# A change to a kernel

A Trainium2 kernel in Tile for eight cores. Each change is traced through the code before it is run; then its result is given, and at the end why.

## The inputs

From the reference program:

~~~python
kernel_name = 'mk_decoder_preln_d1_seqx_r4_80fc40'
~~~

The reference program's inputs, by name, type and shape, before any split over the cores:

~~~text
x: bfloat16 [8, 256, 512]
ctx_512: bfloat16 [8, 256, 128]
L0_attn_Wq: bfloat16 [512, 512]
L0_attn_Wkv: bfloat16 [512, 256]
L0_attn_Wo: bfloat16 [512, 512]
L0_attn_bo: bfloat16 [512]
L0_ffn_gate_w: bfloat16 [32, 512]
L0_ffn_gate_bias: bfloat16 [32]
L0_ffn_w1: bfloat16 [32, 512, 256]
L0_ffn_w2: bfloat16 [32, 256, 512]
L0_ffn_w3: bfloat16 [32, 512, 256]
L0_ffn_shared_gate: bfloat16 [512, 512]
L0_ffn_shared_up: bfloat16 [512, 512]
L0_ffn_shared_down: bfloat16 [512, 512]
~~~

## The kernel

This version passes the check below. Parts that the changes do not touch are left out, as marked.

~~~python
from contextlib import ExitStack
import ml_dtypes
import numpy as np
import concourse.bass as bass
from concourse import mybir
from concourse.libnrt import ArmIdentity
from concourse.replica_groups import crosses_d2d, dma_engine_bitmask_d2d
F32 = mybir.dt.float32
F16 = mybir.dt.float16
BF = mybir.dt.bfloat16
I32 = mybir.dt.int32
AF = mybir.ActivationFunctionType
ALU = mybir.AluOpType
AX = mybir.AxisListType
ET = mybir.EngineType
ALL8 = [list(range(8))]
MESH = ("core_a", "core_b", "hbm")
EPS = 1e-5
WARM = 40
UN = [(0, 0), (0, 1), (1, 0), (1, 1)]
PREV = {3: (0, 0), 5: (0, 1), 7: (0, 2), 9: (0, 3), 11: (1, 0), 13: (1, 1), 15: (1, 2)}
def input_shard_spec():
    return {
        "x": (MESH, None, None),
        "ctx_512": (MESH, None, None),
        "L0_ffn_w1": (MESH, None, None),
        "L0_ffn_w2": (MESH, None, None),
        "L0_ffn_w3": (MESH, None, None),
    }
# ... lines 30 to 42 left out
def _const16():
# ... lines 44 to 46 left out
    iota256 = np.tile(np.concatenate([p, 1024 + p])[None, :], (128, 1))
    c = np.arange(16)[None, :]
    tok = p[:, None] + 128 * (c // 2) + 1024 * (c % 2) - 2047
    iota16 = np.tile(np.arange(16)[None, :], (128, 1))
    iota8 = np.tile(np.arange(8)[None, :] - 64, (128, 1))
# ... lines 52 to 62 left out
def kernel(tc, ins, outs):
# ... lines 64 to 68 left out
    cf_np = np.concatenate([np.eye(128), np.tile(1e-30 * np.arange(1, 33)[None, :], (128, 1))], 1).astype(np.float32)
# ... lines 70 to 73 left out
    dxa = nc.dram_tensor("x3_all", [2, 8, 128, 512], F16)
    dx = [dxa[0], dxa[1]]
    with tc.sbuf_pool(name="sb", bufs=1) as sb, tc.sbuf_pool(name="wk", bufs=2) as wk, \
            tc.psum_pool(name="ps", bufs=1) as ps, tc.manual_schedule(engines={ET.PE}):
        ncnt = [0]
        def S(shape, dt, name, pool=sb, **kw):
            return pool.tile(shape, dt, name=name, **kw)
        def P1(dt=F32, shape=None):
            ncnt[0] += 1
            return ps.tile(shape or [128, 512], dt, name=f"s1_{ncnt[0]}", tag="s1", bufs=4)
        def P2(dt=F32, shape=None):
            ncnt[0] += 1
            return ps.tile(shape or [128, 2, 512], dt, name=f"s2_{ncnt[0]}", tag="s2", bufs=2)
        mm = nc.tensor.matmul
        V, A, G = nc.vector, nc.scalar, nc.gpsimd
        x_sb = S([128, 2, 512], BF, "x_sb")
        for a, eng in enumerate((nc.sync, nc.scalar)):
# ... lines 91 to 94 left out
        wkv = S([128, 4, 256], BF, "wkv")
        nc.sync.dma_start(out=wkv[:], in_=ins["L0_attn_Wkv"][:, :].rearrange("(k p) n -> p k n", p=128))
        wq = S([128, 4, 512], BF, "wq", tag="t4a")
# ... lines 98 to 117 left out
        toff = S([128, 1], F32, "toff")
        nc.sync.dma_start(out=toff[:], in_=off_d[bass.ds(pid, 1), :].squeeze(0).partition_broadcast(128))
        wsg = S([128, 4, 512], BF, "wsg")
        wsu = S([128, 4, 512], BF, "wsu")
# ... lines 122 to 130 left out
        def cc(i):
            return c16[:, offs[i][0]:offs[i][1]]
        id16, tri, iota256, tokid, iota16, iota8, rsel, bdiag, dsel = [cc(i) for i in range(9)]
        idf = cf[:, 0:128]
# ... lines 135 to 145 left out
        def rstd_of(var, n, name):
            ve = S([128, n], F32, name + "_ve")
            V.tensor_scalar(out=ve[:], in0=var, scalar1=EPS, scalar2=None, op0=ALU.add)
            r = S([128, n], F32, name + "_r")
            G.tensor_tensor(out=r[:], in0=ve[:], in1=neghalf[:, 0:n], op=ALU.pow)
            return r
        def warm(n):
            w = P1()
            for _ in range(n):
                mm(w[:, 0:128], lhsT=one16[:], rhs=one16[:], start=True, stop=True)
        LV = slice(64, 256)
        lo, hi = slice(0, 64), slice(64, 128)
        main = ExitStack()
        main.enter_context(tc.manual_schedule(engines={ET.DVE, ET.Activation}))
        xn = S([128, 2, 512], F16, "xn", tag="t2b")
        xT = S([128, 4, 256], F16, "xT", tag="t2a")
        kT = S([128, 4, 256], F16, "kT", tag="t2e")
        qT = S([128, 4, 256], F16, "qT", tag="t2d")
# ... lines 164 to 169 left out
            V.bn_aggr(out=mv1[:, a, :], in_=st1[:, a, :])
            r1.append(rstd_of(mv1[:, a, 1:2], 1, f"ln1{a}"))
        wkr = S([128, 4, 4, 4, 32], BF, "wkr", tag="t4b")
        A.copy(out=wkr[:], in_=wkv[:, :, 0:128].rearrange("p k (g d) -> p k g d", d=32).unsqueeze(3).to_broadcast([128, 4, 4, 4, 32]))
        sab = S([128, 2], F32, "sab")
        for a in range(2):
            V.tensor_scalar(out=xn[:, a, :], in0=x_sb[:, a, :], scalar1=mv1[:, a, 0:1], scalar2=r1[a][:, 0:1],
                            op0=ALU.subtract, op1=ALU.mult)
            tp = P1(F16, [128, 4, 128])
            for k in range(4):
                nc.tensor.transpose(tp[:, k, :], xn[:, a, k * 128:(k + 1) * 128], id16e[:])
            warm(6)
            if a == 0:
                A.copy(out=xT[:, :, 0:128], in_=tp[:])
            else:
                V.tensor_copy(out=xT[:, :, 128:256], in_=tp[:])
            junk = S([128, 512], BF, "junk", wk)
            A.activation(out=junk[:], in_=xn[:, a, :], func=AF.Abs, accum_out=sab[:, a:a + 1])
        esb = S([128, 2], F32, "esb")
        A.activation(out=esb[:], in_=sab[:], func=AF.Exp, scale=-1.0)
        kps = P2(F32, [128, 4, 256])
        for g in range(4):
            for k in range(4):
                mm(kps[:, g, 0:192], lhsT=wkr[:, k, g].rearrange("p r d -> p (r d)"), rhs=xT[:, k, LV], start=k == 0, stop=k == 3)
        V.tensor_scalar(out=esb[:], in0=esb[:], scalar1=1.0, scalar2=float(32 ** 0.5), op0=ALU.add, op1=ALU.mult)
        qr = S([128, 2], F32, "qr")
        V.reciprocal(out=qr[:], in_=esb[:])
        bcq = P1(F32, [128, 256])
        bc2 = S([128, 1, 256], F32, "bc2")
        qps = P2(F32, [128, 4, 256])
        for g in range(4):
            for k in range(4):
                mm(qps[:, g, 0:192], lhsT=wq[:, k, g * 128:(g + 1) * 128], rhs=xT[:, k, LV], start=k == 0, stop=k == 3)
            if g == 0:
                for a in range(2):
                    mm(bcq[:, a * 128:(a + 1) * 128], lhsT=qr[:, a:a + 1].to_broadcast([128, 128]), rhs=idf, start=True, stop=True)
        V.tensor_copy(out=bc2[:, 0, :], in_=bcq[:])
        vps = P1(F32, [128, 2, 128])
        for a in range(2):
            for k in range(4):
                mm(vps[:, a, :], lhsT=xT[:, k, a * 128:(a + 1) * 128], rhs=wkv[:, k, 128:256], start=k == 0, stop=k == 3)
        A.copy(out=kT[:, :, 0:128], in_=kps[:, :, 64:192])
        A.copy(out=kT[:, :, 128:256], in_=kps[:, :, 0:128])
        for hf in range(2):
            V.tensor_tensor(out=qT[:, 2 * hf:2 * hf + 2, LV], in0=qps[:, 2 * hf:2 * hf + 2, 0:192],
                            in1=bc2[:, :, LV].to_broadcast([128, 2, 192]), op=ALU.mult)
        on = S([128, 2, 512], F16, "on", tag="t2b")
        rec1 = S([128, 2, 16], F32, "rec1")
# ... lines 218 to 221 left out
        G.tensor_copy(out=vc[:, :, :, 0:16], in_=ctx[:].rearrange("p a (g d) -> p a g d", d=16))
        pts = {}
        def sa_unit(gp, jp):
            t = P2()
            for jj in range(2):
                j = 2 * jp + jj
                rr = slice(32 * j, 32 * j + 32)
                for gl in range(2):
                    g = 2 * gp + gl
                    for s in range(3):
                        c0 = (gl * 3 + s) * 64
                        mm(t[:, jj, c0:c0 + 64], lhsT=kT[rr, g, 64 * s:64 * s + 128], rhs=qT[rr, g, 64 * (s + 1):64 * (s + 2)],
                           start=True, stop=True)
            pe = S([128, 2, 2, 3, 64], F16, f"pe{gp}{jp}")
            A.activation(out=pe[:].rearrange("p a b c d -> p a (b c d)"), in_=t[:, :, 0:384], func=AF.Exp)
            pts[gp, jp] = pe
        def sa_mask(gp, jp):
            pe = pts[gp, jp]
            V.tensor_tensor(out=pe[:], in0=pe[:], in1=ali[:, gp, jp], op=ALU.mult)
        tks = {}
        def ctx_keys(h):
            tk = tks[h] = P1(BF, [128, 4, 256])
            for gg in range(4):
                g = 4 * h + gg
                for kc in range(2):
                    nc.tensor.transpose(tk[:, gg, kc * 128:(kc + 1) * 128], ctxr[:, kc, g].rearrange("p r d -> p (r d)"), idb[:])
        x1 = S([128, 2, 512], F32, "x1")
        hl = S([128, 2, 32, 2, 16], F16, "hl", tag="t4d")
        q2T = S([128, 2, 8, 128], F16, "q2T")
        oT = S([128, 2, 4, 128], F16, "oT", tag="t2c")
        qn = S([128, 2, 512], F32, "qn", tag="t4e")
        avo = {}
        def av(a, gp):
            o = avo[a, gp] = P1(F32, [128, 8, 33])
            for gl in range(2):
                g = 2 * gp + gl
                if a == 0:
                    for c in range(2):
                        mm(o[0:64, gl * 4:gl * 4 + 4, :], lhsT=one16[:, 0:64],
                           rhs=va[:, c, g, :].unsqueeze(1).to_broadcast([128, 4, 33]), start=c == 0, stop=c == 1)
                for j in range(4):
                    pe = pts[gp, j // 2]
                    for s, pp in (((0, hi),), ((1, lo), (2, hi)))[a]:
                        mm(o[pp, gl * 4 + j, :], lhsT=pe[:, j % 2, gl, s, :], rhs=va[:, s + 1, g, :], start=True, stop=True)
        def av_out(a, gp):
            o = avo[a, gp]
            r = rec1[:, a, gp * 8:gp * 8 + 8]
            V.reciprocal(out=r, in_=o[:, :, 32])
            V.tensor_tensor(out=on[:, a, gp * 256:(gp + 1) * 256].rearrange("p (h d) -> p h d", d=32),
                            in0=o[:, :, 0:32], in1=r.unsqueeze(2).to_broadcast([128, 8, 32]), op=ALU.mult)
        wps, q2ps = {}, {}
        def proj_x(a):
            wp = wps[a] = P1()
            mm(wp[:], lhsT=idb[:], rhs=x_sb[:, a, :], start=True, stop=False)
            mm(wp[:], lhsT=one16[:], rhs=bo[:], start=False, stop=False)
        def proj_t(a):
            tp = P1(F16, [128, 4, 128])
            for k in range(4):
                nc.tensor.transpose(tp[:, k, :], on[:, a, k * 128:(k + 1) * 128], id16e[:])
            V.tensor_copy(out=oT[:, a], in_=tp[:])
        def proj_w(a):
            for k in range(4):
                mm(wps[a][:], lhsT=oT[:, a, k, :], rhs=wo[:, k, :], start=False, stop=k == 3)
        r2s, mv2 = {}, S([128, 2, 2], F32, "mv2")
        def ln2_stats(a):
            wp = wps[a]
            st = S([128, 6], F32, f"st2{a}")
            V.bn_stats(out=st[:], in_=wp[:])
            A.copy(out=x1[:, a, :], in_=wp[:])
            V.bn_aggr(out=mv2[:, a, :], in_=st[:])
            r2s[a] = rstd_of(mv2[:, a, 1:2], 1, f"ln2{a}")
        def ln2_q(a, h):
            cs = slice(256 * h, 256 * h + 256)
            hs = slice(16 * h, 16 * h + 16)
            if a == 0:
                if h == 0:
                    nm = r2s["nm"] = S([128, 1], F32, "nm2")
                    V.scalar_tensor_tensor(out=nm[:], in0=mv2[:, a, 0:1], scalar=-1.0, in1=r2s[a][:], op0=ALU.mult, op1=ALU.mult)
                A.activation(out=hl[:, a, hs, 0, :], in_=x1[:, a, cs].rearrange("p (h d) -> p h d", d=16), func=AF.Identity,
                             scale=r2s[a][:, 0:1], bias=r2s["nm"][:, 0:1])
            V.tensor_scalar(out=qn[:, a, cs], in0=x1[:, a, cs], scalar1=mv2[:, a, 0:1], scalar2=r2s[a][:, 0:1],
                            op0=ALU.subtract, op1=ALU.mult)
            if a == 1:
                G.tensor_copy(out=hl[:, a, hs, 0, :], in_=qn[:, a, cs].rearrange("p (h d) -> p h d", d=16))
        def ln2_lo(a, h):
            cs = slice(256 * h, 256 * h + 256)
            hs = slice(16 * h, 16 * h + 16)
            V.tensor_tensor(out=hl[:, a, hs, 1, :], in0=qn[:, a, cs].rearrange("p (h d) -> p h d", d=16), in1=hl[:, a, hs, 0, :],
                            op=ALU.subtract)
        def q2(a, h):
            tq = P1(F16, [128, 4, 128])
            for i in range(4):
                g = 4 * h + i
                nc.tensor.transpose(tq[:, i, :], hl[:, a, 4 * g:4 * g + 4].rearrange("p h t d -> p (h t d)"), id16e[:])
            V.tensor_copy(out=q2T[:, a, 4 * h:4 * h + 4], in_=tq[:])
# ... lines 317 to 328 left out
        def gate_consts():
            tg = P1(BF, [128, 4, 32])
            for k in range(4):
                nc.tensor.transpose(tg[:, k, :], gw[:, k * 128:(k + 1) * 128], idb[0:32, 0:32])
            V.tensor_copy(out=gwT[:], in_=tg[:])
            V.tensor_copy(out=gwF[:], in_=gwT[:])
            V.tensor_copy(out=gbf[:], in_=gb16[:])
        def gate_sums():
            tc_ = P1(F32, [128, 32])
            for k in range(4):
                mm(tc_[:], lhsT=one16[:], rhs=gwT[:, k, :], start=k == 0, stop=k == 3)
            V.tensor_copy(out=csg[:], in_=tc_[:])
        def scores(u):
            a, gp, jp = u // 8, (u % 8) // 2, u % 2
            t = P2()
            for gl in range(2):
                for kc in range(2):
                    for jj in range(2):
                        rr = slice(32 * (2 * jp + jj), 32 * (2 * jp + jj) + 32)
                        g = 2 * gp + gl
                        c0 = (gl * 2 + kc) * 128
                        mm(t[:, jj, c0:c0 + 128], lhsT=kTr[rr, g, kc * 128:(kc + 1) * 128], rhs=q2T[rr, a, g, :],
                           start=True, stop=True)
            p2 = S([128, 2, 2, 2, 128], F16, "p2", wk, bufs=3)
            A.activation(out=p2[:].rearrange("p a g b c -> p a (g b c)"), in_=t[:], func=AF.Exp, scale=0.25, bias=bm4[:])
            sps[u] = p2
        def avs(u):
            a, gp, jp = u // 8, (u % 8) // 2, u % 2
            if jp == 0:
                avps[a, gp] = P1(F32, [128, 2, 4, 17])
            t = avps[a, gp]
            for gl in range(2):
                for jj in range(2):
                    for kc in range(2):
                        mm(t[:, gl, 2 * jp + jj, :], lhsT=sps[u][:, jj, gl, kc, :], rhs=vc[:, kc, 2 * gp + gl, :],
                           start=kc == 0, stop=kc == 1)
        def fin(a, gp):
            t = avps[a, gp]
            r = rec2[:, a, 8 * gp:8 * gp + 8]
            V.reciprocal(out=r, in_=t[:, :, :, 16].rearrange("p g h -> p (g h)"))
            tmp = S([128, 8, 16], F32, "xtmp", wk)
            V.tensor_tensor(out=tmp[:], in0=t[:, :, :, 0:16].rearrange("p g h d -> p (g h) d"),
                            in1=r.unsqueeze(2).to_broadcast([128, 8, 16]), op=ALU.mult)
            sl = slice(gp * 128, gp * 128 + 128)
            V.tensor_tensor(out=x2[:, a, sl], in0=tmp[:].rearrange("p h d -> p (h d)"), in1=x1[:, a, sl], op=ALU.add)
            V.bn_stats(out=st3[:, a, gp, :], in_=x2[:, a, sl])
        def xtr(a, gp):
            tx = P1(F32, [128, 128])
            nc.tensor.transpose(tx[:], x2[:, a, gp * 128:gp * 128 + 128], idf)
            V.tensor_copy(out=x2T[:, a, gp], in_=tx[:])
        def logits(a, gp):
            if gp == 0:
                lgs[a] = P1(F32, [128, 32])
            mm(lgs[a][:], lhsT=x2T[:, a, gp, :], rhs=gwF[:, gp, :], start=gp == 0, stop=gp == 3)
        def stats3(a):
            V.bn_aggr(out=mv3[:, a, :], in_=st3[:, a])
            r3s[a] = rstd_of(mv3[:, a, 1:2], 1, f"ln3{a}")
        def norm3(a):
            if a == 0:
                V.tensor_scalar(out=x3h[:, a, :], in0=x2[:, a, :], scalar1=mv3[:, a, 0:1], scalar2=r3s[a][:, 0:1],
                                op0=ALU.subtract, op1=ALU.mult)
            else:
                nm = S([128, 1], F32, "nm3")
                V.scalar_tensor_tensor(out=nm[:], in0=mv3[:, a, 0:1], scalar=-1.0, in1=r3s[a][:], op0=ALU.mult, op1=ALU.mult)
                A.activation(out=x3h[:, a, :], in_=x2[:, a, :], func=AF.Identity, scale=r3s[a][:, 0:1], bias=nm[:, 0:1])
        def send3(a):
            with tc.collective(replica_groups=ALL8, shared_outs=[dx[a][:]], sems=1, stream=f"x{a}") as c1:
                c1.remote_dma_broadcast_einops(dx[a][:], x3h[:, a, :], remote_sem=c1.sems[0], repeat="R p f -> S R p f")
                c1.wait_inc(c1.sems[0], 16, acquire=[dx[a][:]])
        def htr(a):
            tp = P1(F16, [128, 4, 128])
            for k in range(4):
                nc.tensor.transpose(tp[:, k, :], x3h[:, a, k * 128:(k + 1) * 128], id16e[:])
            A.copy(out=hT[:, :, a * 128:(a + 1) * 128], in_=tp[:])
        gsc = {}
        def gate_a(a):
            u, sc = S([128, 32], F32, f"gu{a}"), S([128, 32], F32, f"gsc{a}")
            V.scalar_tensor_tensor(out=u[:], in0=csg[:], scalar=mv3[:, a, 0:1], in1=lgs[a][:], op0=ALU.mult, op1=ALU.subtract)
            A.activation(out=sc[:], in_=u[:], func=AF.Exp, scale=r3s[a][:, 0:1])
            gsc[a] = sc
        def gate_b(a):
            def T(shape, n):
                return S(shape, F32, f"{n}{a}")
            sc = gsc[a]
            scb, g8, gt, sel, tv = (T([128, 32], "gscb"), T([128, 4, 8], "g8"), T([128, 8], "gt"), T([128, 32], "gsel"), T([128, 8], "gtv"))
            gs = gss[a]
            V.tensor_scalar(out=sc[:], in0=sc[:], scalar1=1.0, scalar2=None, op0=ALU.add)
            V.reciprocal(out=scr[:, a, :], in_=sc[:])
            V.tensor_tensor(out=scb[:], in0=scr[:, a, :], in1=gbf[:], op=ALU.add)
            for i in range(4):
                V.max(out=g8[:, i, :], in_=scb[:, i * 8:i * 8 + 8])
            V.tensor_tensor(out=gs[:, 0:4], in0=g8[:, :, 0], in1=g8[:, :, 1], op=ALU.add)
            V.max(out=gt[:], in_=gs[:])
            V.scalar_tensor_tensor(out=sel[:].rearrange("p (g e) -> p g e", e=8), in0=gs[:, 0:4].unsqueeze(2).to_broadcast([128, 4, 8]),
                                   scalar=gt[:, 1:2], in1=scb[:].rearrange("p (g e) -> p g e", e=8), op0=ALU.is_ge, op1=ALU.mult)
            V.tensor_tensor(out=sel[:], in0=sel[:], in1=cte, op=ALU.subtract)
            V.max(out=tv[:], in_=sel[:])
            V.tensor_scalar(out=mk[:, a, :], in0=sel[:], scalar1=tv[:, 3:4], scalar2=None, op0=ALU.is_ge)
        for gp, jp in UN:
            sa_unit(gp, jp)
            if (gp, jp) != (0, 0):
                sa_mask(*UN[UN.index((gp, jp)) - 1])
            else:
                for i, (s, dp, a, sp) in enumerate((
                        (0, slice(0, 128), 0, slice(0, 128)), (1, slice(0, 128), 1, slice(0, 128)),
                        (2, lo, 1, hi), (2, hi, 0, hi), (3, lo, 0, hi), (3, hi, 1, lo))):
                    V.tensor_copy(out=va[dp, s, :, 0:32], in_=vps[sp, a, :].rearrange("p (g d) -> p g d", d=32))
            if (gp, jp) == (0, 1):
                ctx_keys(0)
            if (gp, jp) == (1, 0):
                ctx_keys(1)
        A.copy(out=kTr[:, 0:4], in_=tks[0][:])
        A.copy(out=kTr[:, 4:8], in_=tks[1][:])
        av(0, 0)
        sa_mask(1, 1)
        av_out(0, 0)
        warm(4)
        av(0, 1)
        av_out(0, 1)
        proj_x(0)
# ... lines 449 to 454 left out
        av_out(1, 0)
        ln2_stats(0)
        av_out(1, 1)
        ln2_q(0, 0)
        ln2_lo(0, 0)
        ln2_q(0, 1)
        proj_x(1)
        q2(0, 0)
        scores(0)
        scores(1)
        ln2_lo(0, 1)
        q2(0, 1)
        proj_t(1)
        proj_w(1)
        scores(2)
        avs(0)
        ln2_stats(1)
        ln2_q(1, 0)
        ln2_q(1, 1)
        x2T = S([128, 2, 4, 128], F32, "x2T", tag="t4e2")
        hT = S([128, 4, 256], F16, "hT", tag="t2b")
        gss = []
# ... lines 477 to 480 left out
        for u in range(1, 16):
# ... lines 482 to 494 left out
                for k in range(4):
                    logits(0, k)
                gate_a(0)
            if u == 13:
                htr(0)
            if u == 14:
                logits(1, 0)
# ... lines 502 to 510 left out
                stats3(0)
            if u == 11:
                norm3(0)
            if u == 12:
                gate_b(0)
        sg, su = P2(F32, [128, 4, 256]), P2(F32, [128, 4, 256])
        def shared_mm(dst, w, c, fs=range(4)):
            for f in fs:
                for k in range(4):
                    mm(dst[:, f, c * 128:(c + 1) * 128], lhsT=w[:, k, f * 128:(f + 1) * 128], rhs=hT[:, k, c * 128:(c + 1) * 128],
                       start=k == 0, stop=k == 3)
        th = S([128, 4, 256], F32, "th", tag="t4f")
        sT = S([128, 4, 256], BF, "sT", tag="t2d")
        def shared_th(c):
            A.activation(out=th[:, :, c * 128:(c + 1) * 128], in_=sg[:, :, c * 128:(c + 1) * 128], func=AF.Tanh, scale=0.5)
        def shared_act(c):
            cs = slice(c * 128, (c + 1) * 128)
            V.scalar_tensor_tensor(out=th[:, :, cs], in0=th[:, :, cs], scalar=1.0, in1=sg[:, :, cs], op0=ALU.add, op1=ALU.mult)
            V.scalar_tensor_tensor(out=sT[:, :, cs], in0=th[:, :, cs], scalar=0.5, in1=su[:, :, cs], op0=ALU.mult, op1=ALU.mult)
        logits(1, 2)
        shared_mm(sg, wsg, 0, (0,))
        V.bn_aggr(out=mv3[:, 1, :], in_=st3[:, 1])
        xtr(1, 3)
        r3s[1] = rstd_of(mv3[:, 1, 1:2], 1, "ln31")
        logits(1, 3)
        gate_a(1)
        shared_mm(sg, wsg, 0, (1, 2, 3))
        shared_mm(su, wsu, 0, (0,))
        main.enter_context(tc.manual_schedule(engines={ET.Pool}))
        send3(0)
        norm3(1)
        gate_b(1)
        am = S([128, 8, 2, 32], BF, "am")
        with tc.collective(replica_groups=ALL8, shared_outs=[am[:]], sems=1, stream="m") as c2:
            c2.remote_dma_broadcast_einops(am[:], mk[:], remote_sem=c2.sems[0], repeat="R p a e -> S p R a e")
            c2.wait_inc(c2.sems[0], 16, acquire=[am[:]])
        send3(1)
        pidv = nc.vector.partition_id()
        wgt = S([128, 2, 32], F32, "wgt")
        ws = S([128, 2], F32, "ws")
        V.tensor_tensor(out=wgt[:], in0=scr[:], in1=mk[:], op=ALU.mult)
        V.tensor_reduce(out=ws[:], in_=wgt[:], axis=AX.X, op=ALU.add)
        V.tensor_scalar(out=ws[:], in0=ws[:], scalar1=1e-20, scalar2=0.5, op0=ALU.add, op1=ALU.mult)
        V.reciprocal(out=ws[:], in_=ws[:])
        wg16 = S([128, 2, 32], F16, "wg16")
        V.tensor_tensor(out=wg16[:], in0=wgt[:], in1=ws[:].unsqueeze(2).to_broadcast([128, 2, 32]), op=ALU.mult)
        aw = S([128, 8, 2, 32], F16, "aw")
        with tc.collective(replica_groups=ALL8, shared_outs=[aw[:]], sems=1, stream="w") as cw_:
            cw_.remote_dma_broadcast_einops(aw[:], wg16[:], remote_sem=cw_.sems[0], repeat="R p a e -> S p R a e")
            cw_.wait_inc(cw_.sems[0], 16, acquire=[aw[:]])
        htr(1)
        shared_mm(su, wsu, 0, (1, 2, 3))
        shared_th(0)
        shared_act(0)
        mo = S([128, 16, 4], BF, "mo")
        V.tensor_copy(out=mo[:], in_=am[:].rearrange("p r a e -> p (r a) e")[:, :, bass.ds(pidv * 4, 4)])
        pe_ps = P1(F32, [128, 16, 4])
# ... lines 568 to 572 left out
        accs = {}
        def down(i):
            c, cols = parts[i]
            accs[i] = P1()
            for f in range(4):
                mm(accs[i][:, cols], lhsT=sT[:, f, c * 128:(c + 1) * 128], rhs=wsd[:, f, cols], start=f == 0, stop=False)
        shared_mm(sg, wsg, 1)
        shared_mm(su, wsu, 1)
        shared_th(1)
        down(0)
        posi = S([128, 16, 4], I32, "posi")
        V.scalar_tensor_tensor(out=posi[:], in0=mo[:], scalar=-1024.0, in1=pe_ps[:], op0=ALU.mult, op1=ALU.add)
        plo, phi = S([128, 16, 4], I32, "plo"), S([128, 16, 4], I32, "phi")
        V.tensor_scalar(out=phi[:], in0=posi[:], scalar1=4, scalar2=None, op0=ALU.arith_shift_right)
        V.tensor_scalar(out=plo[:], in0=posi[:], scalar1=15, scalar2=None, op0=ALU.bitwise_and)
        oa = S([128, 16, 4, 16], F16, "oa", tag="t2e")
        obt = S([128, 16, 4, 8], F16, "obt")
        obv = S([128, 2, 16, 32], F16, "obv")
        V.tensor_tensor(out=obt[:], in0=phi[:].unsqueeze(3).to_broadcast([128, 16, 4, 8]),
                        in1=iota8.unsqueeze(1).unsqueeze(1).to_broadcast([128, 16, 4, 8]), op=ALU.is_equal)
        V.tensor_tensor(out=obv[:, 0], in0=obt[:].rearrange("p c e j -> p c (e j)"),
                        in1=tokid.unsqueeze(2).to_broadcast([128, 16, 32]), op=ALU.mult)
        ip = P1(F32, [128, 64])
        for q in range(2):
            cs = slice(8 * q, 8 * q + 8)
            V.tensor_tensor(out=oa[:, cs], in0=plo[:, cs].unsqueeze(3).to_broadcast([128, 8, 4, 16]),
                            in1=iota16.unsqueeze(1).unsqueeze(1).to_broadcast([128, 8, 4, 16]), op=ALU.is_equal)
        def slots(t):
            for c in range(16):
                mm(ip[0:64, 32 * t:32 * t + 32], lhsT=oa[:, c].rearrange("p e r -> p (e r)"), rhs=obv[:, t, c, :],
                   start=c == 0, stop=c == 15)
            im = S([64, 32], F16, f"im{t}")
            V.tensor_tensor(out=im[:], in0=ip[0:64, 32 * t:32 * t + 32], in1=bdiag[0:64, :], op=ALU.mult)
            ip2 = P1(F32, [128, 4, 8])
            mm(ip2[:], lhsT=rsel[0:64, :], rhs=im[:], start=True, stop=True)
            isel = S([128, 4, 8], F32, f"isel{t}")
            V.tensor_tensor(out=isel[:], in0=ip2[:], in1=dsel.unsqueeze(1).to_broadcast([128, 4, 8]), op=ALU.mult)
            V.tensor_reduce(out=isum[:, 4 * t:4 * t + 4], in_=isel[:], axis=AX.X, op=ALU.add)
        isum = S([128, 8], F32, "isum")
        slots(0)
        gidx = S([128, 4], I32, "gidx")
        V.tensor_scalar(out=gidx[:], in0=isum[:, 0:4], scalar1=2047.0, scalar2=None, op0=ALU.add)
        xg = [S([128, 512], F16, f"xg{e}") for e in range(4)]
# ... lines 616 to 619 left out
        V.tensor_copy(out=wo_[:], in_=aw[:].rearrange("p r a e -> p (r a) e")[:, :, bass.ds(pidv * 4, 4)])
        V.tensor_tensor(out=obv[:, 1].rearrange("p c (e j) -> p c e j", j=8), in0=obt[:],
                        in1=wo_[:].unsqueeze(3).to_broadcast([128, 16, 4, 8]), op=ALU.mult)
        slots(1)
        gall = S([128, 8, 4], F32, "gall")
        with tc.collective(replica_groups=ALL8, shared_outs=[gall[:]], sems=1, stream="i") as ci:
            ci.remote_dma_broadcast_einops(gall[:], isum[:, 0:4], remote_sem=ci.sems[0], repeat="R p e -> S p R e")
            ci.wait_inc(ci.sems[0], 16, acquire=[gall[:]])
        gloc = S([128, 8, 4], F32, "gloc")
        shared_act(1)
        oball = [S([128, 8, 512], BF, f"oball{e}") for e in range(4)]
        obm = [S([128, 512], BF, f"obm{e}") for e in range(4)]
        ohT = S([128, 4, 8, 256], F16, "ohT")
        tts, xgTs, hps, hds, todo = {}, {}, {}, {}, [(e, r) for e in range(4) for r in range(8)]
        def ex_t(e):
            tp = P1(F16, [128, 4, 128])
            for k in range(4):
                nc.tensor.transpose(tp[:, k, :], xg[e][:, k * 128:(k + 1) * 128], id16)
            xgT = S([128, 4, 128], F16, "xgT", wk)
            V.tensor_copy(out=xgT[:], in_=tp[:])
            xgTs[e] = xgT
        def ex_u(e):
            hps[e] = hpt[:, e % 2].rearrange("p (i f n) -> p i f n", i=2, f=2)
            for i, w in enumerate((w1, w3)):
                for f in range(2):
                    for k in range(4):
                        mm(hps[e][:, i, f, :], lhsT=w[:, e, k, f * 128:(f + 1) * 128], rhs=xgTs[e][:, k, :], start=k == 0, stop=k == 3)
            tts[e] = S([128, 2, 128], F32, "tt", wk)
            A.activation(out=tts[e][:], in_=hps[e][:, 0], func=AF.Tanh, scale=0.5)
        def ex_g(e):
            hp = hps[e]
            V.scalar_tensor_tensor(out=tts[e][:], in0=tts[e][:], scalar=1.0, in1=hp[:, 0], op0=ALU.add, op1=ALU.mult)
            hds[e] = S([128, 2, 128], BF, "hd", wk)
            V.scalar_tensor_tensor(out=hds[e][:], in0=tts[e][:], scalar=0.5, in1=hp[:, 1], op0=ALU.mult, op1=ALU.mult)
        def ex_d(e):
            yp = ypt[:, e % 2]
            for f in range(2):
                mm(yp, lhsT=hds[e][:, f, :], rhs=w2[:, e, f, :], start=f == 0, stop=f == 1)
            A.activation(out=obm[e][:], in_=yp, func=AF.Copy, scale=isum[:, 4 + e:5 + e])
            c3.remote_dma_broadcast_einops(oball[e][:], obm[e][:], remote_sem=c3.sems[e], repeat="R p f -> S p R f")
        def onehots(n):
            for _ in range(n):
                e, r = todo.pop(0)
                V.tensor_scalar(out=ohT[:, e, r, :], in0=iota256, scalar1=gloc[:, r, e:e + 1], scalar2=None, op0=ALU.is_equal)
        def comb(e, i):
            c, cols = parts[i]
            for r in range(8):
                mm(accs[i][:, cols], lhsT=ohT[:, e, r, c * 128:(c + 1) * 128], rhs=oball[e][:, r, cols], start=False,
                   stop=e == 3 and r == 7)
        hpt, ypt = P2(), P2()
        with tc.collective(replica_groups=ALL8, shared_outs=[t[:] for t in oball], sems=4, stream="o") as c3:
            ex_t(0)
            ex_u(0)
            ex_t(1)
            ex_g(0)
            ex_u(1)
# ... lines 676 to 678 left out
            ex_u(2)
            ex_t(3)
            ex_d(1)
            ex_g(2)
            ex_u(3)
            down(1)
            down(2)
            ex_d(2)
            V.tensor_scalar(out=gloc[:], in0=gall[:], scalar1=toff[:, 0:1], scalar2=None, op0=ALU.add)
            ex_g(3)
            ex_d(3)
            onehots(32)
            for e in range(4):
                c3.wait_inc(c3.sems[e], 16, acquire=[oball[e][:]])
        fo = S([128, 2, 512], BF, "fo")
        fin_ = S([128, 8, 2, 512], BF, "fall", tag="big")
        def done(i):
            c, cols = parts[i]
            V.tensor_tensor(out=fo[:, c, cols], in0=accs[i][:, cols], in1=x2[:, c, cols], op=ALU.add)
# ... lines 698 to 701 left out
            for e in (1, 2, 3):
                comb(e, i)
            done(i)
        main.close()
        with tc.collective(replica_groups=ALL8, shared_outs=[fin_[:]], sems=3, stream="f") as c4:
            for arm in tc.SwitchCoreId([ET.Pool, ET.SP, ET.Activation], n=128):
                chip = [ArmIdentity(int(arm) - int(arm) % 8 + k, n=128) for k in range(8)]
                peers = [next(a.pa for a in chip if a.logical == arm.logical - arm.logical % 8 + r) for r in range(8)]
                masks = [dma_engine_bitmask_d2d() if crosses_d2d(peers[r].pnc, peers[0].pnc) else 0xFFFF for r in range(8)]
                me = arm.logical % 8
                if not me:
                    c4.wait_entry_barrier(synchronizes=[fin_[:]])
                for i, (c, cols) in enumerate(parts):
                    if me:
# ... lines 716 to 724 left out
~~~

## The check

Each version is built for the chip and then run in the instruction-level simulator with its race detector on. The run must end, and the outputs must be finite and agree with the reference within bounds. A version can fail by a data race, a semaphore race, a deadlock, NaN or inf, wrong values, a read of memory that it has not written, or a refusal by the build. The simulator fills memory that was never written with NaN and refuses most reads of bytes that still belong to an earlier tile. Tile gives a tile its slot at its first write; tiles of one tag take their slots in the order in which the code first writes them, while other ready work may be reordered; a deadlock over slots is found when the kernel is built.

## Change 1, to the kernel above

~~~diff
--- before.py
+++ after.py
@@ -74,7 +74,8 @@
     dxa = nc.dram_tensor("x3_all", [2, 8, 128, 512], F16)
     dx = [dxa[0], dxa[1]]
     with tc.sbuf_pool(name="sb", bufs=1) as sb, tc.sbuf_pool(name="wk", bufs=2) as wk, \
-            tc.psum_pool(name="ps", bufs=1) as ps, tc.manual_schedule(engines={ET.PE}):
+            tc.psum_pool(name="ps", bufs=1) as ps, ExitStack() as wide, tc.manual_schedule(engines={ET.PE}):
+        ps2 = wide.enter_context(tc.psum_pool(name="ps2", bufs=1))
         ncnt = [0]
         def S(shape, dt, name, pool=sb, **kw):
             return pool.tile(shape, dt, name=name, **kw)
@@ -83,7 +84,7 @@
             return ps.tile(shape or [128, 512], dt, name=f"s1_{ncnt[0]}", tag="s1", bufs=4)
         def P2(dt=F32, shape=None):
             ncnt[0] += 1
-            return ps.tile(shape or [128, 2, 512], dt, name=f"s2_{ncnt[0]}", tag="s2", bufs=2)
+            return ps2.tile(shape or [128, 2, 512], dt, name=f"s2_{ncnt[0]}", tag="s2", bufs=2)
         mm = nc.tensor.matmul
         V, A, G = nc.vector, nc.scalar, nc.gpsimd
         x_sb = S([128, 2, 512], BF, "x_sb")
@@ -170,7 +171,9 @@
             V.bn_aggr(out=mv1[:, a, :], in_=st1[:, a, :])
             r1.append(rstd_of(mv1[:, a, 1:2], 1, f"ln1{a}"))
         wkr = S([128, 4, 4, 4, 32], BF, "wkr", tag="t4b")
-        A.copy(out=wkr[:], in_=wkv[:, :, 0:128].rearrange("p k (g d) -> p k g d", d=32).unsqueeze(3).to_broadcast([128, 4, 4, 4, 32]))
+        wkr_in = wkv[:, :, 0:128].rearrange("p k (g d) -> p k g d", d=32).unsqueeze(3).to_broadcast([128, 4, 4, 4, 32])
+        A.copy(out=wkr[:, :, 0:2], in_=wkr_in[:, :, 0:2])
+        G.tensor_copy(out=wkr[:, :, 2:4], in_=wkr_in[:, :, 2:4])
         sab = S([128, 2], F32, "sab")
         for a in range(2):
             V.tensor_scalar(out=xn[:, a, :], in0=x_sb[:, a, :], scalar1=mv1[:, a, 0:1], scalar2=r1[a][:, 0:1],
@@ -179,39 +182,37 @@
             for k in range(4):
                 nc.tensor.transpose(tp[:, k, :], xn[:, a, k * 128:(k + 1) * 128], id16e[:])
             warm(6)
-            if a == 0:
-                A.copy(out=xT[:, :, 0:128], in_=tp[:])
-            else:
-                V.tensor_copy(out=xT[:, :, 128:256], in_=tp[:])
+            V.tensor_copy(out=xT[:, :, a * 128:(a + 1) * 128], in_=tp[:])
             junk = S([128, 512], BF, "junk", wk)
             A.activation(out=junk[:], in_=xn[:, a, :], func=AF.Abs, accum_out=sab[:, a:a + 1])
         esb = S([128, 2], F32, "esb")
         A.activation(out=esb[:], in_=sab[:], func=AF.Exp, scale=-1.0)
-        kps = P2(F32, [128, 4, 256])
+        kps = [P1(F32, [128, 2, 256]) for _ in range(2)]
         for g in range(4):
             for k in range(4):
-                mm(kps[:, g, 0:192], lhsT=wkr[:, k, g].rearrange("p r d -> p (r d)"), rhs=xT[:, k, LV], start=k == 0, stop=k == 3)
+                mm(kps[g // 2][:, g % 2, 0:192], lhsT=wkr[:, k, g].rearrange("p r d -> p (r d)"), rhs=xT[:, k, LV], start=k == 0, stop=k == 3)
         V.tensor_scalar(out=esb[:], in0=esb[:], scalar1=1.0, scalar2=float(32 ** 0.5), op0=ALU.add, op1=ALU.mult)
         qr = S([128, 2], F32, "qr")
         V.reciprocal(out=qr[:], in_=esb[:])
         bcq = P1(F32, [128, 256])
         bc2 = S([128, 1, 256], F32, "bc2")
-        qps = P2(F32, [128, 4, 256])
+        for a in range(2):
+            mm(bcq[:, a * 128:(a + 1) * 128], lhsT=qr[:, a:a + 1].to_broadcast([128, 128]), rhs=idf, start=True, stop=True)
+        qps = [P2(F32, [128, 2, 512]) for _ in range(2)]
         for g in range(4):
             for k in range(4):
-                mm(qps[:, g, 0:192], lhsT=wq[:, k, g * 128:(g + 1) * 128], rhs=xT[:, k, LV], start=k == 0, stop=k == 3)
-            if g == 0:
-                for a in range(2):
-                    mm(bcq[:, a * 128:(a + 1) * 128], lhsT=qr[:, a:a + 1].to_broadcast([128, 128]), rhs=idf, start=True, stop=True)
-        V.tensor_copy(out=bc2[:, 0, :], in_=bcq[:])
+                mm(qps[g // 2][:, 0, g % 2 * 256:g % 2 * 256 + 192], lhsT=wq[:, k, g * 128:(g + 1) * 128], rhs=xT[:, k, LV], start=k == 0, stop=k == 3)
         vps = P1(F32, [128, 2, 128])
         for a in range(2):
             for k in range(4):
                 mm(vps[:, a, :], lhsT=xT[:, k, a * 128:(a + 1) * 128], rhs=wkv[:, k, 128:256], start=k == 0, stop=k == 3)
-        A.copy(out=kT[:, :, 0:128], in_=kps[:, :, 64:192])
-        A.copy(out=kT[:, :, 128:256], in_=kps[:, :, 0:128])
+        V.tensor_copy(out=kT[:, 0:2, 0:128], in_=kps[0][:, :, 64:192])
+        V.tensor_copy(out=kT[:, 0:2, 128:256], in_=kps[0][:, :, 0:128])
+        A.copy(out=kT[:, 2:4, 0:128], in_=kps[1][:, :, 64:192])
+        A.copy(out=kT[:, 2:4, 128:256], in_=kps[1][:, :, 0:128])
+        V.tensor_copy(out=bc2[:, 0, :], in_=bcq[:])
         for hf in range(2):
-            V.tensor_tensor(out=qT[:, 2 * hf:2 * hf + 2, LV], in0=qps[:, 2 * hf:2 * hf + 2, 0:192],
+            V.tensor_tensor(out=qT[:, 2 * hf:2 * hf + 2, LV], in0=qps[hf][:, 0, :].rearrange("p (g n) -> p g n", g=2)[:, :, 0:192],
                             in1=bc2[:, :, LV].to_broadcast([128, 2, 192]), op=ALU.mult)
         on = S([128, 2, 512], F16, "on", tag="t2b")
         rec1 = S([128, 2, 16], F32, "rec1")
@@ -278,18 +279,21 @@
             tp = P1(F16, [128, 4, 128])
             for k in range(4):
                 nc.tensor.transpose(tp[:, k, :], on[:, a, k * 128:(k + 1) * 128], id16e[:])
-            V.tensor_copy(out=oT[:, a], in_=tp[:])
-        def proj_w(a):
-            for k in range(4):
+            (V.tensor_copy if a == 0 else A.copy)(out=oT[:, a], in_=tp[:])
+        def proj_w(a, ks=range(4)):
+            for k in ks:
                 mm(wps[a][:], lhsT=oT[:, a, k, :], rhs=wo[:, k, :], start=False, stop=k == 3)
         r2s, mv2 = {}, S([128, 2, 2], F32, "mv2")
         def ln2_stats(a):
             wp = wps[a]
             st = S([128, 6], F32, f"st2{a}")
             V.bn_stats(out=st[:], in_=wp[:])
-            A.copy(out=x1[:, a, :], in_=wp[:])
+            if a == 0:
+                A.copy(out=x1[:, a, :], in_=wp[:])
             V.bn_aggr(out=mv2[:, a, :], in_=st[:])
             r2s[a] = rstd_of(mv2[:, a, 1:2], 1, f"ln2{a}")
+            if a == 1:
+                V.tensor_copy(out=x1[:, a, :], in_=wp[:])
         def ln2_q(a, h):
             cs = slice(256 * h, 256 * h + 256)
             hs = slice(16 * h, 16 * h + 16)
@@ -399,26 +403,31 @@
             tp = P1(F16, [128, 4, 128])
             for k in range(4):
                 nc.tensor.transpose(tp[:, k, :], x3h[:, a, k * 128:(k + 1) * 128], id16e[:])
-            A.copy(out=hT[:, :, a * 128:(a + 1) * 128], in_=tp[:])
+            (V.tensor_copy if a == 0 else A.copy)(out=hT[:, :, a * 128:(a + 1) * 128], in_=tp[:])
         gsc = {}
         def gate_a(a):
             u, sc = S([128, 32], F32, f"gu{a}"), S([128, 32], F32, f"gsc{a}")
             V.scalar_tensor_tensor(out=u[:], in0=csg[:], scalar=mv3[:, a, 0:1], in1=lgs[a][:], op0=ALU.mult, op1=ALU.subtract)
             A.activation(out=sc[:], in_=u[:], func=AF.Exp, scale=r3s[a][:, 0:1])
             gsc[a] = sc
+        gts = {}
         def gate_b(a):
-            def T(shape, n):
-                return S(shape, F32, f"{n}{a}")
-            sc = gsc[a]
-            scb, g8, gt, sel, tv = (T([128, 32], "gscb"), T([128, 4, 8], "g8"), T([128, 8], "gt"), T([128, 32], "gsel"), T([128, 8], "gtv"))
-            gs = gss[a]
+            sc, scb = gsc[a], S([128, 32], F32, f"gscb{a}")
             V.tensor_scalar(out=sc[:], in0=sc[:], scalar1=1.0, scalar2=None, op0=ALU.add)
             V.reciprocal(out=scr[:, a, :], in_=sc[:])
             V.tensor_tensor(out=scb[:], in0=scr[:, a, :], in1=gbf[:], op=ALU.add)
+            gts[a] = [scb]
+        def gate_c(a):
+            scb, gs = gts[a][0], gss[a]
+            g8, gt = S([128, 4, 8], F32, f"g8{a}"), S([128, 8], F32, f"gt{a}")
             for i in range(4):
                 V.max(out=g8[:, i, :], in_=scb[:, i * 8:i * 8 + 8])
             V.tensor_tensor(out=gs[:, 0:4], in0=g8[:, :, 0], in1=g8[:, :, 1], op=ALU.add)
             V.max(out=gt[:], in_=gs[:])
+            gts[a].append(gt)
+        def gate_d(a):
+            (scb, gt), gs = gts[a], gss[a]
+            sel, tv = S([128, 32], F32, f"gsel{a}"), S([128, 8], F32, f"gtv{a}")
             V.scalar_tensor_tensor(out=sel[:].rearrange("p (g e) -> p g e", e=8), in0=gs[:, 0:4].unsqueeze(2).to_broadcast([128, 4, 8]),
                                    scalar=gt[:, 1:2], in1=scb[:].rearrange("p (g e) -> p g e", e=8), op0=ALU.is_ge, op1=ALU.mult)
             V.tensor_tensor(out=sel[:], in0=sel[:], in1=cte, op=ALU.subtract)
@@ -426,23 +435,21 @@
             V.tensor_scalar(out=mk[:, a, :], in0=sel[:], scalar1=tv[:, 3:4], scalar2=None, op0=ALU.is_ge)
         for gp, jp in UN:
             sa_unit(gp, jp)
-            if (gp, jp) != (0, 0):
-                sa_mask(*UN[UN.index((gp, jp)) - 1])
-            else:
+            if (gp, jp) == (0, 0):
                 for i, (s, dp, a, sp) in enumerate((
                         (0, slice(0, 128), 0, slice(0, 128)), (1, slice(0, 128), 1, slice(0, 128)),
                         (2, lo, 1, hi), (2, hi, 0, hi), (3, lo, 0, hi), (3, hi, 1, lo))):
                     V.tensor_copy(out=va[dp, s, :, 0:32], in_=vps[sp, a, :].rearrange("p (g d) -> p g d", d=32))
-            if (gp, jp) == (0, 1):
+            if (gp, jp) == (1, 0):
                 ctx_keys(0)
-            if (gp, jp) == (1, 0):
-                ctx_keys(1)
+        for un in UN[:3]:
+            sa_mask(*un)
+        av(0, 0)
+        av_out(0, 0)
+        ctx_keys(1)
+        sa_mask(1, 1)
         A.copy(out=kTr[:, 0:4], in_=tks[0][:])
         A.copy(out=kTr[:, 4:8], in_=tks[1][:])
-        av(0, 0)
-        sa_mask(1, 1)
-        av_out(0, 0)
-        warm(4)
         av(0, 1)
         av_out(0, 1)
         proj_x(0)
@@ -455,19 +462,22 @@
         av_out(1, 0)
         ln2_stats(0)
         av_out(1, 1)
+        proj_x(1)
+        warm(8)
+        proj_t(1)
         ln2_q(0, 0)
         ln2_lo(0, 0)
         ln2_q(0, 1)
-        proj_x(1)
+        warm(8)
         q2(0, 0)
         scores(0)
         scores(1)
         ln2_lo(0, 1)
+        proj_w(1, (0, 1))
+        scores(2)
+        proj_w(1, (2, 3))
+        avs(0)
         q2(0, 1)
-        proj_t(1)
-        proj_w(1)
-        scores(2)
-        avs(0)
         ln2_stats(1)
         ln2_q(1, 0)
         ln2_q(1, 1)
@@ -495,7 +505,7 @@
                 for k in range(4):
                     logits(0, k)
                 gate_a(0)
-            if u == 13:
+            if u == 14:
                 htr(0)
             if u == 14:
                 logits(1, 0)
@@ -511,8 +521,8 @@
                 stats3(0)
             if u == 11:
                 norm3(0)
-            if u == 12:
-                gate_b(0)
+            if u in (11, 12, 13):
+                (gate_b, gate_c, gate_d)[u - 11](0)
         sg, su = P2(F32, [128, 4, 256]), P2(F32, [128, 4, 256])
         def shared_mm(dst, w, c, fs=range(4)):
             for f in fs:
@@ -523,23 +533,28 @@
         sT = S([128, 4, 256], BF, "sT", tag="t2d")
         def shared_th(c):
             A.activation(out=th[:, :, c * 128:(c + 1) * 128], in_=sg[:, :, c * 128:(c + 1) * 128], func=AF.Tanh, scale=0.5)
-        def shared_act(c):
+        def shared_act(c, i):
             cs = slice(c * 128, (c + 1) * 128)
-            V.scalar_tensor_tensor(out=th[:, :, cs], in0=th[:, :, cs], scalar=1.0, in1=sg[:, :, cs], op0=ALU.add, op1=ALU.mult)
-            V.scalar_tensor_tensor(out=sT[:, :, cs], in0=th[:, :, cs], scalar=0.5, in1=su[:, :, cs], op0=ALU.mult, op1=ALU.mult)
+            if i == 0:
+                V.scalar_tensor_tensor(out=th[:, :, cs], in0=th[:, :, cs], scalar=1.0, in1=sg[:, :, cs], op0=ALU.add, op1=ALU.mult)
+            else:
+                V.scalar_tensor_tensor(out=sT[:, :, cs], in0=th[:, :, cs], scalar=0.5, in1=su[:, :, cs], op0=ALU.mult, op1=ALU.mult)
         logits(1, 2)
         shared_mm(sg, wsg, 0, (0,))
         V.bn_aggr(out=mv3[:, 1, :], in_=st3[:, 1])
         xtr(1, 3)
+        shared_mm(sg, wsg, 0, (1,))
         r3s[1] = rstd_of(mv3[:, 1, 1:2], 1, "ln31")
         logits(1, 3)
         gate_a(1)
-        shared_mm(sg, wsg, 0, (1, 2, 3))
-        shared_mm(su, wsu, 0, (0,))
+        shared_mm(sg, wsg, 0, (2, 3))
+        shared_mm(su, wsu, 0)
         main.enter_context(tc.manual_schedule(engines={ET.Pool}))
         send3(0)
         norm3(1)
         gate_b(1)
+        gate_c(1)
+        gate_d(1)
         am = S([128, 8, 2, 32], BF, "am")
         with tc.collective(replica_groups=ALL8, shared_outs=[am[:]], sems=1, stream="m") as c2:
             c2.remote_dma_broadcast_einops(am[:], mk[:], remote_sem=c2.sems[0], repeat="R p a e -> S p R a e")
@@ -554,14 +569,12 @@
         V.reciprocal(out=ws[:], in_=ws[:])
         wg16 = S([128, 2, 32], F16, "wg16")
         V.tensor_tensor(out=wg16[:], in0=wgt[:], in1=ws[:].unsqueeze(2).to_broadcast([128, 2, 32]), op=ALU.mult)
-        aw = S([128, 8, 2, 32], F16, "aw")
-        with tc.collective(replica_groups=ALL8, shared_outs=[aw[:]], sems=1, stream="w") as cw_:
-            cw_.remote_dma_broadcast_einops(aw[:], wg16[:], remote_sem=cw_.sems[0], repeat="R p a e -> S p R a e")
-            cw_.wait_inc(cw_.sems[0], 16, acquire=[aw[:]])
         htr(1)
-        shared_mm(su, wsu, 0, (1, 2, 3))
         shared_th(0)
-        shared_act(0)
+        shared_mm(sg, wsg, 1)
+        shared_mm(su, wsu, 1)
+        shared_th(1)
+        shared_act(0, 0)
         mo = S([128, 16, 4], BF, "mo")
         V.tensor_copy(out=mo[:], in_=am[:].rearrange("p r a e -> p (r a) e")[:, :, bass.ds(pidv * 4, 4)])
         pe_ps = P1(F32, [128, 16, 4])
@@ -576,10 +589,6 @@
             accs[i] = P1()
             for f in range(4):
                 mm(accs[i][:, cols], lhsT=sT[:, f, c * 128:(c + 1) * 128], rhs=wsd[:, f, cols], start=f == 0, stop=False)
-        shared_mm(sg, wsg, 1)
-        shared_mm(su, wsu, 1)
-        shared_th(1)
-        down(0)
         posi = S([128, 16, 4], I32, "posi")
         V.scalar_tensor_tensor(out=posi[:], in0=mo[:], scalar=-1024.0, in1=pe_ps[:], op0=ALU.mult, op1=ALU.add)
         plo, phi = S([128, 16, 4], I32, "plo"), S([128, 16, 4], I32, "phi")
@@ -593,10 +602,14 @@
         V.tensor_tensor(out=obv[:, 0], in0=obt[:].rearrange("p c e j -> p c (e j)"),
                         in1=tokid.unsqueeze(2).to_broadcast([128, 16, 32]), op=ALU.mult)
         ip = P1(F32, [128, 64])
-        for q in range(2):
+        for q, eng in ((1, G), (0, V)):
             cs = slice(8 * q, 8 * q + 8)
-            V.tensor_tensor(out=oa[:, cs], in0=plo[:, cs].unsqueeze(3).to_broadcast([128, 8, 4, 16]),
+            eng.tensor_tensor(out=oa[:, cs], in0=plo[:, cs].unsqueeze(3).to_broadcast([128, 8, 4, 16]),
                             in1=iota16.unsqueeze(1).unsqueeze(1).to_broadcast([128, 8, 4, 16]), op=ALU.is_equal)
+        aw = S([128, 8, 2, 32], F16, "aw")
+        with tc.collective(replica_groups=ALL8, shared_outs=[aw[:]], sems=1, stream="w") as cw_:
+            cw_.remote_dma_broadcast_einops(aw[:], wg16[:], remote_sem=cw_.sems[0], repeat="R p a e -> S p R a e")
+            cw_.wait_inc(cw_.sems[0], 16, acquire=[aw[:]])
         def slots(t):
             for c in range(16):
                 mm(ip[0:64, 32 * t:32 * t + 32], lhsT=oa[:, c].rearrange("p e r -> p (e r)"), rhs=obv[:, t, c, :],
@@ -609,6 +622,7 @@
             V.tensor_tensor(out=isel[:], in0=ip2[:], in1=dsel.unsqueeze(1).to_broadcast([128, 4, 8]), op=ALU.mult)
             V.tensor_reduce(out=isum[:, 4 * t:4 * t + 4], in_=isel[:], axis=AX.X, op=ALU.add)
         isum = S([128, 8], F32, "isum")
+        shared_act(0, 1)
         slots(0)
         gidx = S([128, 4], I32, "gidx")
         V.tensor_scalar(out=gidx[:], in0=isum[:, 0:4], scalar1=2047.0, scalar2=None, op0=ALU.add)
@@ -620,13 +634,18 @@
         V.tensor_copy(out=wo_[:], in_=aw[:].rearrange("p r a e -> p (r a) e")[:, :, bass.ds(pidv * 4, 4)])
         V.tensor_tensor(out=obv[:, 1].rearrange("p c (e j) -> p c e j", j=8), in0=obt[:],
                         in1=wo_[:].unsqueeze(3).to_broadcast([128, 16, 4, 8]), op=ALU.mult)
+        down(0)
         slots(1)
         gall = S([128, 8, 4], F32, "gall")
         with tc.collective(replica_groups=ALL8, shared_outs=[gall[:]], sems=1, stream="i") as ci:
             ci.remote_dma_broadcast_einops(gall[:], isum[:, 0:4], remote_sem=ci.sems[0], repeat="R p e -> S p R e")
             ci.wait_inc(ci.sems[0], 16, acquire=[gall[:]])
         gloc = S([128, 8, 4], F32, "gloc")
-        shared_act(1)
+        shared_act(1, 0)
+        shared_act(1, 1)
+        wide.close()
+        ps3 = wide.enter_context(tc.psum_pool(name="ps3", bufs=1))
+        hy = [ps3.tile([128, 512], F32, name=f"s3_{i}") for i in range(4)]
         oball = [S([128, 8, 512], BF, f"oball{e}") for e in range(4)]
         obm = [S([128, 512], BF, f"obm{e}") for e in range(4)]
         ohT = S([128, 4, 8, 256], F16, "ohT")
@@ -639,7 +658,7 @@
             V.tensor_copy(out=xgT[:], in_=tp[:])
             xgTs[e] = xgT
         def ex_u(e):
-            hps[e] = hpt[:, e % 2].rearrange("p (i f n) -> p i f n", i=2, f=2)
+            hps[e] = hy[e % 2][:].rearrange("p (i f n) -> p i f n", i=2, f=2)
             for i, w in enumerate((w1, w3)):
                 for f in range(2):
                     for k in range(4):
@@ -652,7 +671,7 @@
             hds[e] = S([128, 2, 128], BF, "hd", wk)
             V.scalar_tensor_tensor(out=hds[e][:], in0=tts[e][:], scalar=0.5, in1=hp[:, 1], op0=ALU.mult, op1=ALU.mult)
         def ex_d(e):
-            yp = ypt[:, e % 2]
+            yp = hy[2 + e % 2][:]
             for f in range(2):
                 mm(yp, lhsT=hds[e][:, f, :], rhs=w2[:, e, f, :], start=f == 0, stop=f == 1)
             A.activation(out=obm[e][:], in_=yp, func=AF.Copy, scale=isum[:, 4 + e:5 + e])
@@ -666,9 +685,10 @@
             for r in range(8):
                 mm(accs[i][:, cols], lhsT=ohT[:, e, r, c * 128:(c + 1) * 128], rhs=oball[e][:, r, cols], start=False,
                    stop=e == 3 and r == 7)
-        hpt, ypt = P2(), P2()
         with tc.collective(replica_groups=ALL8, shared_outs=[t[:] for t in oball], sems=4, stream="o") as c3:
+            warm(8)
             ex_t(0)
+            warm(4)
             ex_u(0)
             ex_t(1)
             ex_g(0)
@@ -679,15 +699,17 @@
             ex_u(2)
             ex_t(3)
             ex_d(1)
+            V.tensor_scalar(out=gloc[:], in0=gall[:], scalar1=toff[:, 0:1], scalar2=None, op0=ALU.add)
+            onehots(2)
             ex_g(2)
             ex_u(3)
+            ex_d(2)
+            onehots(2)
+            ex_g(3)
             down(1)
             down(2)
-            ex_d(2)
-            V.tensor_scalar(out=gloc[:], in0=gall[:], scalar1=toff[:, 0:1], scalar2=None, op0=ALU.add)
-            ex_g(3)
             ex_d(3)
-            onehots(32)
+            onehots(28)
             for e in range(4):
                 c3.wait_inc(c3.sems[e], 16, acquire=[oball[e][:]])
         fo = S([128, 2, 512], BF, "fo")
@@ -702,8 +724,9 @@
             for e in (1, 2, 3):
                 comb(e, i)
             done(i)
-        main.close()
-        with tc.collective(replica_groups=ALL8, shared_outs=[fin_[:]], sems=3, stream="f") as c4:
+        with ExitStack() as last:
+            c4 = last.enter_context(tc.collective(replica_groups=ALL8, shared_outs=[fin_[:]], sems=3, stream="f"))
+            main.close()
             for arm in tc.SwitchCoreId([ET.Pool, ET.SP, ET.Activation], n=128):
                 chip = [ArmIdentity(int(arm) - int(arm) % 8 + k, n=128) for k in range(8)]
                 peers = [next(a.pa for a in chip if a.logical == arm.logical - arm.logical % 8 + r) for r in range(8)]
~~~

### Trace

1. The hunks in order:
   - PSUM pools: `s2` moves to a new pool `ps2`, held by the stack `wide`.
   - `wkr`: split between ACT (g 0:2) and Pool (g 2:4).
   - QKV: both `xT` copies go to V. `kps` becomes two `s1` tiles and `qps` two `s2` tiles. The `bcq` matmuls come before `qps`. The `kT` copies are split V/ACT, and `bc2` is copied later.
   - Projections: the `oT` copy for a=1 goes to ACT, `proj_w` takes `ks`, and the `x1` copy for a=1 goes to V.
   - Gating: `htr(0)` copies on V and moves to u=14. `gate_b` is cut into b, c, d at u=11, 12, 13.
   - Self-attention: masks, `ctx_keys`, `av` and `kTr` are reordered.
   - LN2: `proj_x(1)` and `proj_t(1)` come earlier, `q2(0,1)` later, and warms are added.
   - Shared expert: `shared_act` is split, c=1 matmuls come earlier, `down(0)` later.
   - Routing: half of `oa` goes to Pool, and the `aw` collective moves behind it.
   - Experts: `ps3` with four `hy` tiles replaces `hpt, ypt`. `gloc` and some `onehots` come earlier, `down(1)` and `down(2)` later.
   - Tail: `c4` is entered before `main.close()`.

2. PSUM banks. `s1` has 4 × 2 KiB = 4 banks and `s2` has 2 × 4 KiB = 4, so 8 of 8 as before. After `wide.close()`, `ps3` holds four [128, 512] F32 tiles, 4 × 2 KiB, the space just freed. Might four tiles in a list with no tag share one slot? Each has its own `name=f"s3_{i}"`. The helper `S`, where no tag is given, likewise passes only a name from one `return`, and such tiles must be separate, so names separate them. Does anything touch `sg` or `su` after the close? The last readers are `shared_act(1, 0)` and `shared_act(1, 1)`, directly before it; `ex_u` and `ex_d` use only `hy`. Tile orders the first write to `hy` after those readers.

3. `wkr`. The Pool input has free dims k (step 256), g (32), r (0), d (1): four, within the four step/count pairs that the Trainium skill's SBUF page gives an operand. Output rows are contiguous runs of 256. Both operands are SBUF. The two halves cover g 0..3, and the `kps` matmuls read all of it under Tile's tracking.

4. `kps` and `qps`. `kps[g // 2][:, g % 2, 0:192]`: g=0 gives tile 0, columns 0:192; g=1 gives 256:448; g=3 is in tile 1. `qps` uses bank 0 of each tile at 0 or 256. Does a second `start` in a bank hurt the first group? The PSUM page of the Trainium skill says `first_mm` clears bits, not data, and each group ends (k=3) before the next begins, so the sums stay. The reader's rearrange with g=2, n=256, then 0:192, matches. `kT` keeps its halves 64:192 and 0:128 for all four g.

5. `s1` slots there. `kps` 0, `kps` 1, `bcq`, `vps` make exactly four. Does `vps` need one of the other three freed first? The earlier holders are `tp` and warm tiles, read by `xT` copies or by nobody, so all four fit. `tks[0]` comes after `sa_unit(1, 0)` and needs one freed: V's `kT` copies of `kps[0]` precede it in the code and wait only on earlier PE work. The `bcq` matmul needs `qr`, from ACT's Exp of `sab`, which needs only `xn`. No cycle. Both `qps` tiles fill `s2`; `sa_unit(0, 0)` waits for the V multiply of hf=0, issued earlier.

6. Self-attention order. `av(0, 0)` reads `pts[0,0]` and `pts[0,1]`, both masked by `for un in UN[:3]`. `av(0, 1)` reads `pts[1,0]` and `pts[1,1]`; `sa_mask(1, 1)` precedes it. `va` is filled in the first trip. Tiles in order: `tks0`, o00, `tks1`, o01, then `wps[0]` as the fifth. o00 was released by `av_out(0, 0)` and `tks0` by the ACT copy, both earlier in code. No slot cycle.

7. LN2 stretch. `proj_t(1)` reads `on[:, 1]`, complete after `av_out(1, 1)`. `wps[1]` stays live; beside it come one warm, `tp`, `tq`, then `avps[0,0]`: at most three or four, each transient copied by an earlier instruction. Does `scores(2)` run before its queries exist? u=2 gives a=0, gp=1, g=2,3; `q2(0, 0)` writes g 0..3. First use of g=4 is u=4, after `q2(0, 1)`. The `wps[1]` accumulation is interrupted by `scores` and warms, but those write other banks, so its bits survive. `x1[:, 1]` is written by V before `ln2_q(1, 0)`.

8. Gates. `gate_b(0)` at u=11 needs `gsc[0]`, set by `gate_a(0)`. Its u is in a left-out line, so this cannot be settled; in the loop body that block stands ahead of the `u in (11, 12, 13)` line, so u=11 or earlier suffices. `gts[a]` holds `[scb]`, then `[scb, gt]`, and the unpacking in `gate_d` matches. `mk[:, 0]` is ready at u=13, before the `am` send. At u=14 `htr(0)` adds one `s1` tile beside `avps[1,3]` and `lgs[1]`: three, with one left for a transpose. `x3h[:, 0]` was written at u=11.

9. Shared expert. c=0 and c=1 share banks of `sg`. `shared_th(0)` on ACT precedes `shared_mm(sg, wsg, 1)`: could PE collide with that read? Tile serialises two engines on one bank, so PE waits for ACT and V's `shared_act(0, 0)` then waits for PE. c=0 data survives the clearing of bits. `shared_act(0, 1)` writes `sT` for c=0 before `down(0)`; the original put `down(0)` before `shared_act(1)`, so part 0 is c=0. Both c=1 pieces are written before `down(1)` and `down(2)`.

10. Routing. The Pool half of `oa` covers c 8..15 and V covers 0..7; `slots` reads all 16. Operands are SBUF: `plo` merges to (32, broadcast 16) and `iota16` has at most three free dims. `plo` is written earlier by V. The Trainium skill does not list compares Pool lacks; integers up to 15 are exact. The `aw` send reads `wg16`, earlier on V, and `wo_` reads `aw` later, still after `wait_inc`. Pool order is `am`, `send3(1)`, `oa`, `aw`: `oa` needs `am`, already received; `aw` needs no later receive. All cores run the same order, so no cross-core cycle.

11. `s1` late: `ip` live across both `slots`, `accs[0]`, and one `ip2`: three. Afterwards `accs[0]` plus transients, then three accumulators. `onehots` totals 2 + 2 + 28 = 32, and `gloc` is written before the first two. `gall` was sent before `c3`, so V's earlier wait does not depend on `c3`. `hy[0]` is rewritten by `ex_u(2)` after `ex_g(0)`.

12. Contexts. `wide.close()` and `main.close()` close out of nesting order with schedules or the collective. The printed lines show no instruction reordered unsafely: `c4` entry still follows all `c3` waits, and its stream is its own.

13. Weighing. No step found an unordered access, a missing writer or a slot cycle. The riskiest new access is the reuse of the `ps2` banks by `hy`, closed by `shared_act(1, 1)` standing before `wide.close()`. What remains open is the unseen u of `gate_a(0)`, the Pool compare, and the builder's view of the non-nested closings. The forecast is a pass.

Verdict before the run: it passes the check (chance of passing: 80 in 100).

### Result

The version was refused by the build.

~~~text
AssertionError: tensor_tensor on nc.gpsimd: is_equal with in0 dt.int32, in1 dt.float16 and out dt.float16 has no Pool-engine datapath: with a floating-point out the Pool engine runs only pow, or add, subtract and mult on floating-point inputs (neuron-cc: NCC_IBIR766 "the Pool engine only supports pow/add/subtract/mult for float TensorTensor", or NCC_IXCG966 / NCC_IXCG083 when in0 is a 32- or 64-bit integer); use nc.vector.tensor_tensor
~~~

## Trying a fix

The build refuses a Pool `tensor_tensor` with `is_equal`, in0 int32, in1 float16 and out float16: with a floating-point out, Pool runs only pow, add, subtract and mult. Change 1 brings this in with `for q, eng in ((1, G), (0, V))`. For q=1, `eng` is `G`, in0 is the I32 tile `plo`, in1 is `iota16`, and `oa` is F16. The fault is the choice of engine; operand shapes and values play no part. The trace left this compare open. A repair can supply an engine that has the compare, and the kernel ran both halves on `V` before the change. Only that assignment is taken back; the half order, the later `aw` send and all else stay. The other printed Pool work the change adds, the second half of `wkr`, is a plain copy.

~~~diff
--- before.py
+++ after.py
@@ -603,7 +603,7 @@
                         in1=tokid.unsqueeze(2).to_broadcast([128, 16, 32]), op=ALU.mult)
         ip = P1(F32, [128, 64])
-        for q, eng in ((1, G), (0, V)):
+        for q in (1, 0):
             cs = slice(8 * q, 8 * q + 8)
-            eng.tensor_tensor(out=oa[:, cs], in0=plo[:, cs].unsqueeze(3).to_broadcast([128, 8, 4, 16]),
+            V.tensor_tensor(out=oa[:, cs], in0=plo[:, cs].unsqueeze(3).to_broadcast([128, 8, 4, 16]),
                             in1=iota16.unsqueeze(1).unsqueeze(1).to_broadcast([128, 8, 4, 16]), op=ALU.is_equal)
         aw = S([128, 8, 2, 32], F16, "aw")
~~~

Both compares now go to the Vector engine in the form the passing kernel used, and together they still write all 16 columns of `oa` before `slots(0)`. No tile or slot is added. The refusal stopped the build at this line, so later parts were not yet tested: the close of `wide`, the four `ps3` tiles in the freed 4 banks, and `c4` entered before `main.close()`. Their order looks sound, so a pass is likelier than not. Chance of passing: 77 in 100.

The patched version passed the check.

The run confirms that the build accepts the version with both `oa` compares on `V`, and that the rest of change 1 passes with it; the patched version was not run on a chip. The patch cures the fault for the check, since the refused instruction is gone and no order is added beyond the queue of `V`. It takes back only the move of one half of `oa` to Pool. The kept trip order was not tested alone.

## Why change 1 failed

The deciding rule comes from the build's message: the op and the dtypes together decide whether Pool can run a `tensor_tensor`, and with a floating-point output a compare is outside its set whatever the inputs are. The integer input puts the call outside a second time. Before the change both trips of the `oa` loop were `V.tensor_tensor`, which kept the compare off Pool.

On a chip. The build refuses this version, so no program exists and nothing reaches a chip.

The trace in hindsight. Step 10 went wrong. It reached the right instruction, but took not having found a prohibition as permission, and with "integers up to 15 are exact" it weighed exactness where legality was the question. Step 13 left "the Pool compare" open and still forecast a pass.

The printed code showed warning signs. The kernel's visible Pool arithmetic is `G.tensor_tensor(... op=ALU.pow)` from `ve` into `r`, both `F32`, with copies otherwise. Before the change nothing printed had a compare or mixed integer and float inputs on Pool.

Two reasons about waits were also unsound. Step 10 said `am` was "already received" at that place in the Pool order, and step 12 leaned on `c4` entry coming after all `c3` waits, as if those waits held anything. `wait_inc` by default executes nothing; later accesses to the acquired buffers wait. Step 7 also counted one warm tile beside `wps[1]`; the change puts two `warm(8)` calls between `proj_x(1)` and `q2(0, 0)`, and each call takes its own `s1` tile, which nothing copies, although step 7 called each transient tile copied. None of these errors concerns this refusal, and the patched version passed with those lines unchanged.

To carry over. When a change moves an elementwise `tensor_tensor` from the Vector engine to Pool, check the op together with all three dtypes: by this message a floating-point output allows only `pow`, or add, subtract and mult on floating-point inputs. Not having found a prohibition does not establish that the op is legal.
